# A change to a kernel

A Trainium2 kernel in raw Bass. Each change is traced through the code before it is run; then its result is given, and at the end why.

## The inputs

The reference program's inputs, by name, type and shape:

~~~text
L0_attn_x: float32 [16, 256, 128]
L0_attn_gamma_in: float32 [128]
L0_attn_Wq: float32 [128, 1024]
L0_attn_Wk: float32 [128, 1024]
L0_attn_Wv: float32 [128, 1024]
L0_attn_gnn_w: float32 [2, 64, 64]
L0_attn_gnn_b: float32 [2, 64]
L0_attn_lin_w: float32 [64, 64]
L0_attn_lin_b: float32 [64]
L0_attn_Wo: float32 [1024, 128]
L0_attn_gamma_out: float32 [128]
L0_ffn_norm_weight: float32 [128]
L0_ffn_router_weight: float32 [8, 128]
L0_ffn_gate_up_weight: float32 [8, 704, 128]
L0_ffn_down_weight: float32 [8, 128, 352]
L0_ffn_residual_alpha: float32 []
~~~

## The kernel

This version passes the check below. Parts that the changes do not touch are left out, as marked.

~~~python
# ... lines 1 to 3 stand in the diff
P = 128
BATCHES, TOKENS, DIM = 16, 256, 128
HEADS, DHEAD = 16, 64
PAIRS = HEADS // 2
DOUBLES = PAIRS // 2
TILES = TOKENS // P
HD = HEADS * DHEAD
ALL = BATCHES * TOKENS
EXPERTS, HID = 8, 352
CHOICES = 2
SIDE = TILES * CHOICES
EARLY = BATCHES - 2
ROOM = BATCHES * TILES
FIRST = EARLY * SIDE - EXPERTS
STEPS = BATCHES * SIDE + EXPERTS - 1
DONE = EARLY * SIDE + EXPERTS - 1
BINS = 2 * EXPERTS
RING = 8
CHUNK = 4
CHUNKS_OUT = BATCHES * TILES // CHUNK
CHUNKS_DONE = EARLY * TILES // CHUNK
ROWS = ALL * CHOICES
# ... lines 26 to 31 stand in the diff
EPS_LN, EPS_RMS = 1e-5, 1e-6
MASKED = -3.0e38
SCALE = DHEAD ** -0.5
f32, f32r, bf16, u32 = mybir.dt.float32, mybir.dt.float32r, mybir.dt.bfloat16, mybir.dt.uint32
ALU = mybir.AluOpType
ACT = mybir.ActivationFunctionType
X = mybir.AxisListType.X
assert SLOT_ROWS % (CLEAR * P) == 0 and RING % 2 == 0
class Signal:
    def __init__(self, sem, per):
        self.sem, self.per = sem, per
    def wait(self, engine, turn, k):
        engine.wait_ge(self.sem, turn * self.per + k)
def build_program(nc, x, wq, wk, wv, wvT, gnn_w, gnn_b, lin_wT, lin_b, wo, gamma_in, gamma_out,
                  norm_w, routerT, guT, downT, alpha, slots, pairs, out):
    ctx = ExitStack()
    attn = ExitStack()
    def sb(name, shape, dt=f32, where=ctx):
        return where.enter_context(nc.sbuf_tensor(name, shape, dt))
    def sem(name):
        return ctx.enter_context(nc.semaphore(name))
    with ctx:
        bank = [ctx.enter_context(nc.psum_tensor(f"bank{i}", [P, 512], f32)) for i in range(8)]
        x_all = sb("x_all", [P, BATCHES * TILES, DIM])
# ... lines 56 to 61 stand in the diff
        warm = sb("warm", [P, 1])
        rtT = sb("rtT", [P, EXPERTS])
        alph = sb("alph", [P, 1])
        lb = sb("lb", [P, 1])
        gin = sb("gin", [P, 1])
        yb = sb("yb", [P, 1])
        yT = sb("yT", [P, TOKENS])
# ... lines 69 to 74 left out
        z4 = sb("z4", [P, SIDE, ROW])
# ... lines 76 to 81 left out
        gap = sb("gap", [P, TILES])
        ratio = sb("ratio", [P, TILES])
# ... lines 84 to 86 left out
        eq_bf = sb("eq_bf", [P, SIDE + 1, EXPERTS], bf16)
# ... lines 88 to 91 left out
        place = sb("place", [P, SIDE, EXPERTS])
        pre_sb = sb("pre_sb", [P, SIDE + 1, EXPERTS])
        row_f = sb("row_f", [P, SIDE])
        row_now = sb("row_now", [P, SIDE], u32)
# ... lines 96 to 110 left out
        bin_tiles = sb("bin_tiles", [P, BINS])
        bin_start = sb("bin_start", [P, BINS + 1])
        bin_end = sb("bin_end", [P, BINS])
        bin_gap = sb("bin_gap", [P, BINS])
        bin_next = sb("bin_next", [P, BINS])
        step_f = sb("step_f", [P, 2, STEPS])
        step_expert = sb("step_expert", [P, STEPS], u32)
# ... lines 118 to 123 stand in the diff
        raw = at("raw", [P, 3, HD])
        wvt = at("wvt", [P, PAIRS, P])
        linT = at("linT", [P, P])
        maskf = at("maskf", [P, 2, 2, DHEAD], bf16)
        before_f = at("before_f", [P, P])
        w_hi = at("w_hi", [P, 2, HD], f32r)
        w_lo = at("w_lo", [P, 2, HD], f32r)
# ... lines 131 to 137 left out
        gt0 = at("gt0", [P, PAIRS, 2, TOKENS])
        gt1 = at("gt1", [P, PAIRS, 2, P])
        gvT = at("gvT", [P, 4, TOKENS])
        vT = at("vT", [P, PAIRS, TOKENS])
        aT = at("aT", [P, PAIRS, TOKENS])
# ... lines 143 to 148 left out
        wo_sb = at("wo_sb", [P, PAIRS, P])
# ... lines 150 to 153 left out
        lwo = at("lwo", [P, PAIRS, P])
# ... lines 155 to 170 left out
        raw_gu = sb("raw_gu", [P, 2, 2 * HID])
        dn = sb("dn", [P, EXPERTS, NC, DIM])
        gu_hi = sb("gu_hi", [P, EXPERTS, 2 * HID], f32r)
        ssg = sb("ssg", [P, 2, HID])
# ... lines 175 to 185 left out
        w_gu = [sem(f"w_gu{i}") for i in range(2)]
# ... lines 187 to 198 left out
        s_qk, a_qk = Signal(sem("s_qk"), PAIRS), Signal(sem("a_qk"), PAIRS)
        s_s = Signal(sem("s_s"), PAIRS)
        d_max = Signal(sem("d_max"), 2 * PAIRS)
        a_exp = Signal(sem("a_exp"), 2 * PAIRS)
        d_e = Signal(sem("d_e"), PAIRS)
        d_w = Signal(sem("d_w"), PAIRS)
        p_deg = Signal(sem("p_deg"), PAIRS)
        p_g = Signal(sem("p_g"), PAIRS)
        s_t, a_gt = Signal(sem("s_t"), PAIRS), Signal(sem("a_gt"), PAIRS)
        s_vt, a_vt = Signal(sem("s_vt"), 4), Signal(sem("a_vt"), 4)
        a_d = Signal(sem("a_d"), PAIRS)
        d_d = Signal(sem("d_d"), PAIRS)
        s_deg = Signal(sem("s_deg"), PAIRS)
        d_a = Signal(sem("d_a"), PAIRS)
# ... lines 213 to 216 left out
        a_f2, s_og = Signal(sem("a_f2"), DOUBLES), Signal(sem("s_og"), PAIRS)
# ... lines 218 to 222 left out
        s_lg, a_ratio = Signal(sem("s_lg"), 1), Signal(sem("a_ratio"), 1)
        d_ch = Signal(sem("d_ch"), 11)
        s_pre = Signal(sem("s_pre"), 1)
        d_pl = Signal(sem("d_pl"), 5)
        z_free = Signal(sem("z_free"), 16 * SIDE)
        w_clear, d_tab, d_pre, d_zt = sem("w_clear"), sem("d_tab"), sem("d_pre"), sem("d_zt")
        w_zin = [sem(f"w_zin{i}") for i in range(RING)]
        w_row = [sem(f"w_row{i}") for i in range(RING)]
        w_got = [sem(f"w_got{i}") for i in range(CHUNKS_OUT)]
        d_sum, p_sum, d_part, p_part = sem("d_sum"), sem("p_sum"), sem("d_part"), sem("p_part")
        s_tz, a_zh, d_zlo = Signal(sem("s_tz"), 1), Signal(sem("a_zh"), 1), Signal(sem("d_zlo"), 1)
# ... lines 234 to 240 stand in the diff
            return bass.ds(b * TILES, TILES)
        SMALL_ALL = 12 * 16
        FOLD_ALL = 6 * 16
        POWERS = (3, 9, 13)
        NORMED = 14
        GAP, ONE_HOT = 3, 7
        TABLE_FIRST, TABLE_REST = 16, 38
        LOGITS, PLACES = slice(0, TILES * EXPERTS), slice(0, (SIDE + 1) * EXPERTS)
        AUX_Z, AUX_LOGITS, AUX_PLACES = slice(P, 3 * P), slice(3 * P, 3 * P + TILES * EXPERTS), \
            slice(3 * P + TILES * EXPERTS, 3 * P + TILES * EXPERTS + (SIDE + 1) * EXPERTS)
# ... lines 251 to 265 left out
        def _(sp):
            xv = x.rearrange("(t p) d -> p t d", p=P)
            sp.dma_start(x_all[:, 0:TILES, :], xv[:, 0:TILES, :]).then_inc(w_x0, 16)
            sp.dma_start(raw[:, 0, :], wq).then_inc(w_raw[0], 16)
            sp.dma_start(raw[:, 1, :], wk).then_inc(w_raw[1], 16)
            sp.dma_start(gin[:, :], gamma_in).then_inc(w_gin, 16)
            sp.dma_start(raw[:, 2, :], wv).then_inc(w_raw[2], 16)
            sp.dma_start(wo_sb[:, :, :], wo.rearrange("(g p) d -> p g d", p=P)).then_inc(w_fold, 16)
            sp.dma_start(wvt[:, :, :], wvT.rearrange("(g p) d -> p g d", p=P)).then_inc(w_fold, 16)
            sp.wait_ge(k_pads, 1)
            for h in range(2):
                at_ = slice(h * DHEAD, (h + 1) * DHEAD)
                sp.dma_start(linT[at_, at_], lin_wT).then_inc(w_fold, 16)
                sp.dma_start(lb[at_, :], lin_b).then_inc(w_fold, 16)
            for h in range(2):
                at_ = slice(h * DHEAD, (h + 1) * DHEAD)
                for l in range(2):
                    sp.dma_start(gw[at_, l, at_], gnn_w[l]).then_inc(w_small, 16)
                    sp.dma_start(gb[at_, l:l + 1], gnn_b[l:l + 1, :].rearrange("o d -> d o")).then_inc(w_small, 16)
            for dst, src in ((normw[:, :], norm_w), (rtT[:, :], routerT),
                             (gout[:, :], gamma_out.to_broadcast([P, DIM])),
                             (alph[:, :], alpha.to_broadcast([P, 1]))):
                sp.dma_start(dst, src).then_inc(w_small, 16)
            sp.dma_start(x_all[:, TILES:, :], xv[:, TILES:, :]).then_inc(w_x, 16)
            sp.wait_ge(k_consts, 1)
            for r in range(0, SLOT_ROWS, CLEAR * P):
                sp.dma_start(slots[r:r + CLEAR * P, :].rearrange("(p r) d -> p (r d)", p=P),
                             zero[:, :]).then_inc(w_clear, 16)
            sp.wait_ge(k_low, 2)
            sp.wait_ge(k_vlow, 2)
            sp.wait_ge(k_casts, 2)
# ... lines 297 to 305 stand in the diff
            def fetch(k):
                t = slice(k * CHUNK, (k + 1) * CHUNK)
                sp.dma_start(got[:, t, :, :], pv[:, t, :, :]).then_inc(w_got[k], 16)
            def store(k):
                if k in BY_POOL:
                    sp.wait_ge(p_sum, BY_POOL.index(k) + 1)
                else:
                    sp.wait_ge(d_sum, sum(i not in BY_POOL for i in range(k)) + 1)
                t = slice(k * CHUNK, (k + 1) * CHUNK)
                sp.dma_start(ov[:, t, :], x_all[:, t, :]).then_inc(w_out, 16)
            def all_rows(j):
                for slot in range(RING):
                    sp.wait_ge(w_row[slot], 16 * used_before(j, slot))
            def load(j, row):
                if j >= RING:
                    sp.wait_ge(w_row[j % RING], 16 * (j // RING))
                sp.dma_start(zin[:, j % RING, :], slots[bass.ds(row, P), :]).then_inc(w_zin[j % RING], 16)
# ... lines 323 to 328 stand in the diff
                    z_free.wait(sp, BATCHES, 0)
                if j % RING == 0:
                    n = min(RING, STEPS - j)
                    sp.load(load_reg[:n], step_row[0:1, j:j + n])
                    rows = [sp.snap(r, min_val=0, max_val=SLOT_ROWS - P) for r in load_reg[:n]]
                load(j, rows[j % RING])
# ... lines 335 to 338 left out
                store(k)
            all_rows(STEPS)
            for k in range(CHUNKS_DONE, CHUNKS_OUT):
                fetch(k)
            for k in range(2, CHUNKS_OUT):
                store(k)
# ... lines 345 to 350 stand in the diff
            nc.gpsimd.memset(ident[:, :], 0.0)
            nc.gpsimd.memset(maskf[:, :, :, :], 0.0)
            nc.gpsimd.memset(pick[:, :, :], 0.0)
            nc.gpsimd.memset(idw[:, :], 0.0).then_inc(k_shape, 1)
            pool.wait_ge(k_shape, 1)
            nc.gpsimd.affine_select(out=ident[:, :], in_=ident[:, :], compare_op=ALU.not_equal, fill=1.0,
# ... lines 357 to 363 left out
            def low_values():
                pool.wait_ge(k_high, 3)
                for h in range(2):
                    cols = slice(h * 512, (h + 1) * 512)
                    nc.gpsimd.tensor_tensor(v_lo[:, cols], raw[:, 2, cols], v_hi[:, cols].bitcast(f32),
                                            ALU.subtract).then_inc(k_vlow, 1)
            def late_constants():
# ... lines 371 to 387 left out
                nc.gpsimd.iota(zero[:, :].rearrange("p (r d) -> p r d", d=ROW)[:, :, ID].bitcast(u32),
                               pattern=[[1, CLEAR]], base=ROWS, channel_multiplier=CLEAR)
# ... lines 390 to 396 left out
            def deviation(b, step, d_step):
                d_ln.wait(pool, b, d_step)
                nc.gpsimd.tensor_tensor(rstd[:, :], ve[:, :], half[:, 0:TILES], ALU.pow).then_inc(p_ln.sem, 1)
# ... lines 400 to 414 left out
            def token_power(p, i):
                d_st.wait(pool, p, POWERS[i])
                nc.gpsimd.tensor_tensor(rs4[:, :], ve4[:, :], half[:, :], ALU.pow).then_inc(p_st.sem, 1)
            def scatter(p, c):
                nc.gpsimd.indirect_dma_start(slots, bass.IndirectOffsetOnAxis(ap=row_now[:, c:c + 1], axis=0),
                                             z4[:, c, :], None).then_inc(z_free.sem, 16)
            def rows_out(j):
                d_zout.wait(pool, j, 1)
                nc.gpsimd.indirect_dma_start(
                    pairs, bass.IndirectOffsetOnAxis(ap=zin[:, j % RING, ID:ID + 1].bitcast(u32), axis=0),
                    zout[:, j % RING, :], None, bounds_check=ROWS - 1, oob_is_err=False).then_inc(w_row[j % RING], 16)
            def total(k, n):
                t = slice(k * CHUNK, (k + 1) * CHUNK)
                pool.wait_ge(w_got[k], 16)
                nc.gpsimd.tensor_tensor(got[:, t, 0, :], got[:, t, 0, :], got[:, t, 1, :], ALU.add).then_inc(p_part, 1)
# ... lines 430 to 439 stand in the diff
                degrees(b, 0)
                degrees(b, 1)
                graph(b, 2)
                degrees(b, 2)
                graph(b, 3)
                graph(b, 4)
# ... lines 446 to 453 left out
                graph(b, 5)
                if routed is not None:
                    for c in range(SIDE):
                        scatter(routed, c)
                degrees(b, 5)
                graph(b, 6)
# ... lines 460 to 482 stand in the diff
            deviation(0, 1, 7)
            low_values()
            late_constants()
            batch(0, None, None, 1)
            p_deg.wait(pool, 0, PAIRS)
            p_ln.wait(pool, 1, 2)
            pool.wait_ge(k_low, 2)
            pool.wait_ge(k_vlow, 2)
            pool.wait_ge(k_casts, 2)
            pool.wait_ge(k_fold, 3)
# ... lines 493 to 519 stand in the diff
            for n, k in enumerate(BY_POOL):
                total(k, n)
        @block.tensor
        def _(pe):
            def product(o, st, mo, first, last, **more):
                nc_mm = nc.tensor.matmul
                return nc_mm(o, st, mo, start=first, stop=last, **more)
# ... lines 527 to 538 left out
            def folded_rest():
                pe.wait_ge(k_kept, 2)
                for g in range(PAIRS):
                    product(bank[7][:, 0:P], wvt[:, g, :], wo_sb[:, g, :], g == 0, g == PAIRS - 1)
                for g in range(PAIRS):
                    mm = product(bank[7][:, P:P + 1], wo_sb[:, g, :], lb[:, :], g == 0, g == PAIRS - 1)
                mm.then_inc(k_fold, 1)
            def x_transposed(b, earlier):
                d_ln.wait(pe, b, 8)
                if earlier is not None:
                    a_exp.wait(pe, earlier, 2 * PAIRS - 1)
# ... lines 550 to 552 left out
            def values(b, c, earlier):
                t, h = c % 2, c // 2
                if c == 0:
# ... lines 556 to 559 left out
                    else:
                        a_gt.wait(pe, earlier, PAIRS)
                        d_z2.wait(pe, earlier, DOUBLES)
                if c == 1 and earlier is not None:
                    a_gt.wait(pe, earlier, PAIRS)
                    a_g1.wait(pe, earlier, DOUBLES)
                if c == 2 and earlier is not None:
                    a_d.wait(pe, earlier, PAIRS)
# ... lines 568 to 572 left out
            def queries_keys(b, n, earlier=None):
# ... lines 574 to 582 left out
                product3(bank[0][:, TOKENS:], w_hi[:, 1, cols], w_lo[:, 1, cols],
                         xt_hi[:, :], xt_lo[:, :]).then_inc(s_qk.sem, 1)
            def scores(b, n, before=None, routed=None):
# ... lines 586 to 589 left out
                if n == 1 and routed is not None:
                    d_ch.wait(pe, routed, 1)
# ... lines 592 to 654 left out
            def layer1(b, d):
                if isinstance(b, int) and b == 0 and d == 0:
                    pe.wait_ge(w_small, SMALL_ALL)
                a_d.wait(pe, b, 2 * d + 2)
                if d == 0:
                    a_qk.wait(pe, b, PAIRS)
# ... lines 661 to 666 left out
            def layer2_in(b, d):
                a_f1.wait(pe, b, d + 1)
                if L2_IN_BANKS[d] in (3, 4):
                    a_gt.wait(pe, b, PAIRS)
# ... lines 671 to 675 left out
            def layer2(b, d):
                a_g1.wait(pe, b, d + 1)
                if L2_BANKS[d] in (3, 4):
                    a_gt.wait(pe, b, PAIRS)
# ... lines 680 to 693 left out
            def output_graph(b, n):
                a_f2.wait(pe, b, n // 2 + 1)
                product(bank[7][:, 0:TOKENS], lwo[:, n, :],
                        f2T[:, n // 2 % 2, n % 2 * TOKENS:(n % 2 + 1) * TOKENS], False, False).then_inc(s_og.sem, 1)
            def output_attended(b, n):
                d_a.wait(pe, b, n + 1)
                mm = product(bank[7][:, 0:TOKENS], wo_sb[:, n, :], aT[:, n, :], False, n == PAIRS - 1)
                if n == PAIRS - 1:
                    mm.then_inc(s_y.sem, 1)
            def batch(b, before, routed, after):
# ... lines 704 to 715 left out
                if before is not None:
                    output_graph(before, 4)
                values_transposed(b, 2)
                if before is not None:
                    output_attended(before, 4)
                    output_graph(before, 5)
# ... lines 722 to 727 left out
                if before is not None:
                    output_attended(before, 5)
                    output_graph(before, 6)
# ... lines 731 to 733 left out
                if before is not None:
                    output_graph(before, 7)
# ... lines 736 to 738 left out
                if before is not None:
                    output_attended(before, 6)
                degrees(b, 0)
                if before is not None:
                    output_attended(before, 7)
# ... lines 744 to 761 left out
                output_attended(b, 0)
# ... lines 763 to 766 left out
                output_attended(b, 1)
# ... lines 768 to 777 left out
                output_attended(b, 2)
# ... lines 779 to 787 left out
                output_graph(b, 0)
                output_graph(b, 1)
                output_attended(b, 3)
                layer2_in(b, 2)
                layer1(b, 3)
                output_graph(b, 2)
# ... lines 794 to 802 left out
                output_graph(b, 3)
# ... lines 804 to 812 left out
            def logits(p, o):
                if isinstance(p, int) and p == BATCHES - 1:
# ... lines 815 to 820 left out
            def places(p, o, free=None):
                d_ch.wait(pe, p, ONE_HOT)
# ... lines 823 to 826 left out
                for c in range(SIDE):
                    mm = product(o[:, c + 1:, :], ones_bf[:, :],
                                 eq_bf[:, c:c + 1, :].to_broadcast([P, SIDE - c, EXPERTS]), False, c == SIDE - 1,
# ... lines 830 to 835 left out
            def slots_transposed(j):
                pe.wait_ge(w_zin[j % RING], 16 * (j // RING + 1))
                nc.tensor.transpose(bank[4][:, 0:P], zin[:, j % RING, 0:DIM], ident[:, :]).then_inc(s_tz.sem, 1)
            def sorted_gate_up(j, e):
# ... lines 840 to 842 left out
                def half_of(w, part):
                    return w[:, bass.ds(e, 1), part * HID:(part + 1) * HID].rearrange("p o h -> p (o h)")
                for part in range(2):
                    mm = product3(bank[2 * part + j % 2][:, 0:HID], sz_hi[:, j % 2, :], sz_lo[:, j % 2, :],
                                  half_of(gu_hi, part), half_of(gu_lo, part))
# ... lines 848 to 867 left out
            def sorted_down(j, e):
                a_ht.wait(pe, j, 1)
                if j >= 1:
                    d_zout.wait(pe, j - 1, 1)
                routed(j)
                for c in range(NC):
# ... lines 874 to 889 stand in the diff
                    if live(j):
                        sorted_gate_up(j, expert[j])
                    if live(j + 1):
                        d_zlo.wait(pe, j + 1, 1)
                        if j + 1 == FIRST:
# ... lines 895 to 902 stand in the diff
                    if live(j + 1):
                        expert[j + 1] = load_expert(j + 1)
                    if live(j - 1):
                        hidden_transposed(j - 1)
            pe.wait_ge(k_ident, 1)
            x_transposed(0, None)
            pe.wait_ge(k_low, 2)
            queries_keys(0, 0)
            values(0, 0, None)
            queries_keys(0, 1)
            pe.wait_ge(k_casts, 1)
            batch(0, None, None, 1)
            batch(1, 0, None, 2)
# ... lines 916 to 929 stand in the diff
        def _(act):
            def copy(o, i, **more):
                return nc.scalar.activation(o, i, ACT.Copy, **more)
            def high_weights():
                for n, o, scale in ((0, w_hi[:, 0, :], 1.0), (1, w_hi[:, 1, :], SCALE), (2, v_hi[:, :], 1.0)):
                    act.wait_ge(w_raw[n], 16)
                    copy(o, raw[:, n, :], scale=scale).then_inc(k_high, 1)
            def folded_lin(part):
                act.wait_ge(k_fold, part + 1)
                copy(lwo[:, 4 * part:4 * part + 4, :],
                     bank[7][:, :].rearrange("p (g n) -> p g n", g=4)).then_inc(k_kept, 1)
            def x_high(b):
                s_xt.wait(act, b, 1)
                copy(xt_hi[:, :], bank[6][:, 0:TOKENS], scale=gin[:, :]).then_inc(a_xt.sem, 1)
            def values(b, c):
                s_v.wait(act, b, c + 1)
                t, h = c % 2, c // 2
                copy(vnat[:, t, h * 512:(h + 1) * 512], bank[VALUE_BANKS[c]][:, :]).then_inc(a_v.sem, 1)
            def queries_keys(b, n):
                s_qk.wait(act, b, n + 1)
                copy(qk[:, n % 2, :], bank[0][:, :]).then_inc(a_qk.sem, 1)
# ... lines 951 to 960 left out
            def values_transposed(b, i):
                s_vt.wait(act, b, i + 1)
                copy(vT[:, 2 * i:2 * i + 2, :],
                     bank[TURNED_BANKS[i]][:, :].rearrange("p (n i) -> p n i", n=2)).then_inc(a_vt.sem, 1)
            def graph(b, n):
                s_t.wait(act, b, n + 1)
                copy(gt0[:, n, :, :], bank[3][:, :].rearrange("p (a i) -> p a i", a=2))
                copy(gt1[:, n, :, :], bank[4][:, 0:2 * P].rearrange("p (a i) -> p a i", a=2)).then_inc(a_gt.sem, 1)
            def mixed_values(b, n):
# ... lines 970 to 972 left out
                copy(gvT[:, n % 4, :], bank[5][:, MIX]).then_inc(a_d.sem, 1)
            def gelu1(b, d):
                if isinstance(b, int) and b == 0 and d == 0:
# ... lines 976 to 981 left out
            def layer2_in(b, d):
                s_g1.wait(act, b, d + 1)
                if d >= 2:
                    s_h2.wait(act, b, d - 1)
                copy(g1[:, d % 2, :, :, :],
                     bank[L2_IN_BANKS[d]][:, :].rearrange("p (m t d) -> p m t d", m=2, t=TILES)).then_inc(a_g1.sem, 1)
            def gelu2(b, d):
                d_z2.wait(act, b, d + 1)
                if d >= 2:
# ... lines 991 to 996 stand in the diff
                exps(b, 0, 1)
                queries_keys(b, 2)
                values(b, 2)
                exps(b, 1, 0)
                values(b, 3)
                queries_keys(b, 3)
# ... lines 1003 to 1009 left out
                if routed is not None:
                    shares_ratio(routed)
# ... lines 1012 to 1029 left out
                queries_keys(b, 7)
                graph(b, 3)
                exps(b, 6, 0)
                exps(b, 6, 1)
                mixed_values(b, 2)
                graph(b, 4)
                exps(b, 7, 0)
# ... lines 1037 to 1046 stand in the diff
                graph(b, 7)
# ... lines 1048 to 1059 stand in the diff
                    queries_keys(after, 0)
                if before is not None:
                    tokens_transposed(before, bank[6])
                if after is not None:
                    queries_keys(after, 1)
                gelu2(b, 3)
                if after is not None:
                    values(after, 0)
            def tokens_transposed(p, o):
                s_zt.wait(act, p, 1)
                copy(zT[:, :], o[:, 0:TOKENS], scale=normw[:, :]).then_inc(a_zt.sem, 1)
            def shares_ratio(p):
                d_ch.wait(act, p, GAP)
                nc.scalar.activation(ratio[:, :], gap[:, :], ACT.Exp, scale=-1.0).then_inc(a_ratio.sem, 1)
            def slots_high(j):
# ... lines 1075 to 1077 left out
                copy(sz_hi[:, j % 2, :], bank[4][:, 0:P], scale=normw[:, :]).then_inc(a_zh.sem, 1)
            def silu(j):
                s_gu.wait(act, 2 * j, 1)
                if j >= 2:
                    d_hid.wait(act, j - 2, 1)
                nc.scalar.activation(ssg[:, j % 2, :], bank[j % 2][:, 0:HID], ACT.Silu).then_inc(a_silu.sem, 1)
            def hidden_transposed(j):
                s_ht.wait(act, j, 1)
                if j >= 2:
                    s_down.wait(act, j - 2, 1)
# ... lines 1088 to 1093 stand in the diff
                    if live(j):
                        silu(j)
                    if live(j + 2):
# ... lines 1097 to 1106 stand in the diff
            act.wait_ge(w_gin, 16)
            x_high(0)
            queries_keys(0, 0)
            values(0, 0)
            queries_keys(0, 1)
            batch(0, None, None, 1)
            batch(1, 0, None, 2)
            with act.Fori(2, BATCHES - 1) as b:
# ... lines 1115 to 1118 left out
        def _(dve):
            V = nc.vector
            def low_weights(n):
                dve.wait_ge(k_high, n + 1)
                V.scalar_tensor_tensor(w_lo[:, n, :], raw[:, n, :], (1.0, SCALE)[n], w_hi[:, n, :].bitcast(f32),
                                       ALU.mult, ALU.subtract).then_inc(k_low, 1)
# ... lines 1125 to 1138 left out
            def folded_values():
# ... lines 1140 to 1143 left out
                V.tensor_tensor(cy_lo[:, :], bank[7][:, 0:P], cy_hi[:, :].bitcast(f32),
                                ALU.subtract).then_inc(k_cy, 1)
# ... lines 1146 to 1163 left out
            def normalise(b, step, power, o, src):
                p_ln.wait(dve, b, power)
                for t in range(TILES):
                    done = V.tensor_scalar(o[:, t, :], src(t), mv_[:, t, 0:1], rstd[:, t:t + 1],
                                           ALU.subtract, ALU.mult)
                done.then_inc(d_ln.sem, 1)
            def x_tile(b):
                return lambda t: x_all[:, bass.ds(b * TILES + t, 1), :].rearrange("p o d -> p (o d)")
# ... lines 1172 to 1185 left out
            def x_low(b):
                a_xt.wait(dve, b, 1)
                V.scalar_tensor_tensor(xt_lo[:, :], bank[6][:, 0:TOKENS], gin[:, :],
                                       xt_hi[:, :].bitcast(f32), ALU.mult, ALU.subtract).then_inc(d_xt.sem, 1)
# ... lines 1190 to 1214 left out
            def difference(b, n):
                s_deg.wait(dve, b, n + 1)
                V.tensor_tensor(dT[:, :], bank[5][:, MIX], vT[:, n, :], ALU.subtract).then_inc(d_d.sem, 1)
# ... lines 1218 to 1220 left out
            def output_bias(b):
                s_y.wait(dve, b, 1)
                V.tensor_scalar(yT[:, :], bank[7][:, 0:TOKENS], yb[:, :], None, ALU.add).then_inc(d_yT.sem, 1)
# ... lines 1224 to 1231 left out
                V.tensor_tensor(z1[:, d % 2, :].rearrange("p (n i) -> p n i", n=2),
                                bank[L1_BANK][:, :].rearrange("p (n i) -> p n i", n=2), vT[:, 2 * d:2 * d + 2, :],
                                ALU.add).then_inc(d_z1.sem, 1)
            def layer2_out(b, d):
                s_h2.wait(dve, b, d + 1)
                if d >= 2:
# ... lines 1238 to 1248 stand in the diff
                if routed is not None:
                    take_logits(routed, bank[6][:, LOGITS])
                if before is None:
                    small_weights()
                    dve.wait_ge(w_x, 16)
                if after is not None:
# ... lines 1255 to 1278 left out
                if before is not None:
                    output_bias(before)
# ... lines 1281 to 1325 left out
                if before is not None:
                    norm_tokens(before, 2)
                if after is not None:
                    norm_step(after, 4)
                if before is not None:
                    norm_tokens(before, 3)
# ... lines 1332 to 1340 stand in the diff
                if after is not None:
                    norm_step(after, 5)
                if before is not None:
                    norm_tokens(before, 5)
                layer1_out(b, 2)
# ... lines 1346 to 1354 stand in the diff
                    table_first(2)
                difference(b, 7)
                attended(b, 7)
                if before is not None:
                    norm_tokens(before, 7)
                    norm_tokens(before, 8)
                    norm_tokens(before, 9)
                layer1_out(b, 3)
                if after is not None:
                    x_low(after)
                if before is not None:
# ... lines 1366 to 1381 stand in the diff
                def __init__(self, steps, turn, n):
                    self.steps, self.turn, self.n = steps, turn, n
                def done(self, ins):
                    self.n += 1
                    ins.then_inc(self.steps.sem, 1)
                def ready(self):
# ... lines 1388 to 1390 left out
            def norm_tokens(p, step):
                now = tokens(p)
                x1 = x_all[:, now, :]
                def tile(whole, t):
                    return whole[:, bass.ds(p * TILES + t, 1), :].rearrange("p o d -> p (o d)")
# ... lines 1396 to 1412 left out
                def normalised(src, s, power):
                    p_st.wait(dve, p, power)
                    for t in range(TILES):
                        last = V.tensor_scalar(t4[:, t, :], src(t), mv4[:, t, 0:1], rs4[:, t:t + 1],
                                               ALU.subtract, ALU.mult)
# ... lines 1418 to 1467 left out
            def take_logits(p, o):
                s_lg.wait(dve, p, 1)
                Steps(d_ch, p, 0).done(V.tensor_copy(lg[:, :, :], o.rearrange("p (t e) -> p t e", t=TILES)))
            def choose(p, part):
                if part == 0:
                    s = Steps(d_ch, p, 1)
# ... lines 1474 to 1478 left out
                    s.done(V.tensor_tensor(gap[:, :], top[:, :, 0], top[:, :, 1], ALU.subtract))
# ... lines 1480 to 1482 left out
                elif part == 'index':
                    s = Steps(d_ch, p, 3)
# ... lines 1485 to 1489 left out
                elif part == 'hot':
                    s = Steps(d_ch, p, 5)
# ... lines 1492 to 1497 left out
                    s.done(V.tensor_copy(eq_bf[:, 0:SIDE, :], eq[:, :, :, :].rearrange("p r t e -> p (r t) e")))
                    assert s.n == ONE_HOT
                else:
                    def w(r):
                        return z4[:, r * TILES:(r + 1) * TILES, SHARE]
                    a_ratio.wait(dve, p, 1)
                    s = Steps(d_ch, p, 7)
                    s.done(V.tensor_scalar(ratio1[:, :], ratio[:, :], 1.0, None, ALU.add))
# ... lines 1506 to 1510 left out
                    s.done(V.tensor_tensor(w(1), w(0), ratio[:, :], ALU.mult))
                    assert s.n == d_ch.per
# ... lines 1513 to 1515 left out
            def place_tokens(p, part):
                if part == 0:
                    dve.wait_ge(d_pre, p + 1)
                    s = Steps(d_pl, p, 0)
                    s.done(V.tensor_tensor(place[:, :, :], pre_sb[:, 0:SIDE, :],
                                           next_row[:, :].unsqueeze(1).to_broadcast([P, SIDE, EXPERTS]), ALU.add))
# ... lines 1522 to 1524 left out
                    s.done(V.tensor_tensor(next_row[:, :], next_row[:, :], pre_sb[:, SIDE, :], ALU.add))
# ... lines 1526 to 1532 left out
            class Table:
# ... lines 1534 to 1546 left out
                def counts(self):
                    self.ready()
                    self.then(V.tensor_tensor(used[:, :], next_row[:, :], first_row[:, :], ALU.subtract))
                    self.ready()
            REST = STEPS - FIRST
            def table_first(i):
# ... lines 1553 to 1587 left out
                if i == 4:
# ... lines 1589 to 1591 left out
                    t.then(V.tensor_tensor(used[:, :], last_step[:, :], tiles_full[:, :], ALU.subtract))
                    assert t.n == TABLE_FIRST
            def table_rest(i):
# ... lines 1595 to 1597 left out
                if i == 0:
# ... lines 1599 to 1604 left out
                    t.then(V.tensor_tensor(bin_tiles[:, early], tiles_early[:, :], done[:, :], ALU.subtract))
# ... lines 1606 to 1617 left out
                if i == 3:
                    t = Table(TABLE_FIRST + 9)
                    t.ready()
                    t.then(V.tensor_tensor(bin_tiles[:, late], tiles_all[:, :], tiles_early[:, :], ALU.subtract))
# ... lines 1622 to 1626 left out
                if i == 4:
# ... lines 1628 to 1631 left out
                    t.then(V.tensor_tensor(bin_gap[:, :], bin_start[:, 1:], bin_start[:, 0:BINS], ALU.subtract))
                    t.ready()
                    t.then(V.tensor_tensor(bin_gap[:, :], bin_gap[:, :], bin_tiles[:, :], ALU.subtract))
# ... lines 1635 to 1657 left out
            def slots_low(j):
                a_zh.wait(dve, j, 1)
                V.scalar_tensor_tensor(sz_lo[:, j % 2, :], bank[4][:, 0:P], normw[:, :],
                                       sz_hi[:, j % 2, :].bitcast(f32), ALU.mult, ALU.subtract).then_inc(d_zlo.sem, 1)
            def sorted_hidden(j):
# ... lines 1663 to 1666 left out
                V.tensor_tensor(shid[:, j % 2, 0:HID], bank[2 + j % 2][:, 0:HID], ssg[:, j % 2, :],
                                ALU.mult).then_inc(d_hid.sem, 1)
            def slots_out(j):
# ... lines 1670 to 1672 left out
                V.tensor_scalar(zout[:, j % RING, :], bank[7][:, 0:DIM], zin[:, j % RING, SHARE:SHARE + 1], None,
# ... lines 1674 to 1702 left out
                    table_rest(j - 29)
            def total(k, n):
                t = slice(k * CHUNK, (k + 1) * CHUNK)
                dve.wait_ge(w_got[k], 16)
                V.tensor_tensor(got[:, t, 0, :], got[:, t, 0, :], got[:, t, 1, :], ALU.add).then_inc(d_part, 1)
                dve.wait_ge(d_part, n + 1)
                V.tensor_tensor(x_all[:, t, :], x_all[:, t, :], got[:, t, 0, :], ALU.add).then_inc(d_sum, 1)
# ... lines 1710 to 1723 stand in the diff
                        taken_from_bank(j - 2)
                        slots_out(j - 2)
                    routed(j)
            dve.wait_ge(w_x0, 16)
            for i in range(5):
                norm_step(0, i)
# ... lines 1730 to 1739 left out
            with dve.Fori(2, BATCHES - 1) as b:
# ... lines 1741 to 1745 left out
def kernel(**inputs):
    import numpy as np
    import concourse.bacc as bacc
    from concourse.bass_utils import run_bass_kernel_spmd
    a = {n[3:]: np.asarray(v) for n, v in inputs.items()}
    given = dict(
# ... lines 1752 to 1755 left out
        routerT=a["ffn_router_weight"].T, guT=a["ffn_gate_up_weight"].transpose(0, 2, 1),
# ... lines 1757 to 1760 left out
    slots = nc.dram_tensor("slots", (SLOT_ROWS, ROW), f32, kind="Internal").ap()
    pairs = nc.dram_tensor("pairs", (ROWS + CLEAR * P, DIM), f32, kind="Internal").ap()
# ... lines 1763 to 1766 left out
~~~

## The check

Each version is built for the chip and then run in the instruction-level simulator with its race detector on. The run must end, and the outputs must be finite and agree with the reference within bounds. A version can fail by a data race, a semaphore race, a deadlock, NaN or inf, wrong values, a read of memory that it has not written, or a refusal by the build. The simulator fills memory that was never written with NaN and refuses most reads of bytes that still belong to an earlier tile. The race detector takes semaphore waits and drains, with what follows from them, as order. Queue order serves between TensorE's matmuls and transposes, except in the row-tile case below; on another engine it does not order a compute instruction's write after an earlier compute instruction's read, whatever the distance. It also counts as data races, when nothing orders them, two engines on one PSUM bank and 32-partition quadrant, reads included; two matmuls from different row tiles of one tiling mode into one bank and quadrant; and two Pool instructions in which different Q7 cores both read or both write the same 16 partitions, the cores being counted from each operand's start partition. A wait on an engine's compute instruction covers its earlier compute instructions. Most reads of SBUF or PSUM bytes last written under another tensor's name are refused, padding included.

## Change 1, to the kernel above

~~~diff
--- before.py
+++ after.py
@@ -1,3 +1,4 @@
+import math
 from contextlib import ExitStack
 import concourse.bass as bass
 from concourse import mybir
@@ -26,6 +27,8 @@
 ROW = DIM + 2
 ID, SHARE = DIM, DIM + 1
 CLEAR = 8
+PART = 2 * HID // (BATCHES - 2)
+WIDE = 2 * HID - (BATCHES - 3) * PART
 SLOT_ROWS = (EXPERTS * ROOM + EXPERTS) * P
 CHUNKS = [(c, min(P, HID - c)) for c in range(0, HID, P)]
 NC = len(CHUNKS)
@@ -56,6 +59,7 @@
         y_now = sb("y_now", [P, TILES, DIM])
         ident = sb("ident", [P, P])
         half = sb("half", [P, TILES])
+        inv_e = sb("inv_e", [P, TILES])
         gout = sb("gout", [P, DIM])
         normw = sb("normw", [P, 1])
         hold = sb("hold", [P, 2])
@@ -118,6 +122,9 @@
         step_row = sb("step_row", [P, STEPS], u32)
         zin = sb("zin", [P, RING, ROW])
         gu_lo = sb("gu_lo", [P, EXPERTS, 2 * HID], f32r)
+        zin_flat = zin[:, :, :].rearrange("p r d -> p (r d)")
+        gu_part = zin_flat[:, 0:EXPERTS * WIDE].rearrange("p (e h) -> p e h", e=EXPERTS)
+        gu_top = zin_flat[:, EXPERTS * WIDE:2 * EXPERTS * WIDE].bitcast(f32r).rearrange("p (e h) -> p e h", e=EXPERTS)
         zero = gu_lo[:, :, :].rearrange("p e h -> p (e h)")[:, 0:CLEAR * ROW].bitcast(f32)
         def at(name, shape, dt=f32):
             return sb(name, shape, dt, attn)
@@ -234,7 +241,8 @@
         s_gu, a_silu, d_hid = Signal(sem("s_gu"), 1), Signal(sem("a_silu"), 1), Signal(sem("d_hid"), 1)
         s_ht, a_ht = Signal(sem("s_ht"), 1), Signal(sem("a_ht"), 1)
         s_down, d_zout = Signal(sem("s_down"), 1), Signal(sem("d_zout"), 1)
-        k_gu_hi, k_gu_lo, w_out = sem("k_gu_hi"), sem("k_gu_lo"), sem("w_out")
+        k_gu_hi, w_out = sem("k_gu_hi"), sem("w_out")
+        w_part, a_top, p_low = Signal(sem("w_part"), 16), Signal(sem("a_top"), 1), Signal(sem("p_low"), 1)
         def xt(t):
             return slice(t * P, (t + 1) * P)
         def tokens(b):
@@ -297,9 +305,17 @@
             sp.wait_ge(k_fold, 3)
             for c, (at_, n) in enumerate(CHUNKS):
                 sp.dma_start(dn[0:n, :, c, :], downT[:, at_:at_ + n, :].rearrange("e p d -> p e d")).then_inc(w_dn, 16)
-            for e in range(EXPERTS):
-                if e >= 2:
-                    sp.wait_ge(k_gu_lo, e - 1)
+            for e in range(2):
+                sp.dma_start(raw_gu[:, e, :], guT[e]).then_inc(w_gu[e], 16)
+            def part_load(b):
+                sp.dma_start(gu_part, guT[:, :, bass.ds((b - 1) * PART, WIDE)].rearrange("e p h -> p e h")).then_inc(
+                    w_part.sem, 16)
+            part_load(1)
+            with sp.Fori(2, BATCHES - 1) as b:
+                p_low.wait(sp, b - 1, 0)
+                part_load(b)
+            for e in range(2, EXPERTS):
+                sp.wait_ge(k_gu_hi, e - 1)
                 sp.dma_start(raw_gu[:, e % 2, :], guT[e]).then_inc(w_gu[e % 2], 16)
             ov = out.rearrange("(t p) d -> p t d", p=P)
             pv = pairs[0:ROWS, :].rearrange("(t p c) d -> p t c d", p=P, c=CHOICES)
@@ -323,6 +339,7 @@
             load_reg = [sp.alloc_register(f"load_row{i}") for i in range(RING)]
             for j in range(STEPS):
                 if j == 0:
+                    p_low.wait(sp, BATCHES - 2, 0)
                     sp.wait_ge(d_tab, TABLE_FIRST)
                 if j == FIRST:
                     sp.wait_ge(d_tab, TABLE_REST)
@@ -345,6 +362,7 @@
             sp.wait_ge(w_out, 16 * CHUNKS_OUT)
         @block.gpsimd
         def _(pool):
+            nc.gpsimd.memset(inv_e[:, :], math.exp(-1.0))
             nc.gpsimd.memset(half[:, :], -0.5).then_inc(k_half, 1)
             nc.gpsimd.memset(gw[:, :, :], 0.0)
             nc.gpsimd.memset(linT[:, :], 0.0).then_inc(k_pads, 1)
@@ -430,10 +448,15 @@
                 pool.wait_ge(p_part, n + 1)
                 nc.gpsimd.tensor_tensor(x_all[:, t, :], x_all[:, t, :], got[:, t, 0, :], ALU.add).then_inc(p_sum, 1)
                 pool.wait_ge(p_sum, n + 1)
-            def gate_up_low(e):
-                pool.wait_ge(k_gu_hi, e + 1)
-                nc.gpsimd.tensor_tensor(gu_lo[:, e, :], raw_gu[:, e % 2, :], gu_hi[:, e, :].bitcast(f32),
-                                        ALU.subtract).then_inc(k_gu_lo, 1)
+            def gate_up_low(b):
+                if isinstance(b, int):
+                    pool.wait_ge(w_clear, 16 * (SLOT_ROWS // (CLEAR * P)))
+                a_top.wait(pool, b, 0)
+                nc.gpsimd.tensor_tensor(gu_lo[:, :, bass.ds((b - 1) * PART, WIDE)], gu_part, gu_top.bitcast(f32),
+                                        ALU.subtract).then_inc(p_low.sem, 1)
+            def shares_ratio(p):
+                d_ch.wait(pool, p, GAP)
+                nc.gpsimd.tensor_tensor(ratio[:, :], inv_e[:, :], gap[:, :], ALU.pow).then_inc(a_ratio.sem, 1)
             def batch(b, before, routed, after):
                 graph(b, 0)
                 graph(b, 1)
@@ -460,23 +483,16 @@
                 degrees(b, 6)
                 graph(b, 7)
                 degrees(b, 7)
+                if before is not None and after is not None:
+                    gate_up_low(b)
                 if after is not None:
                     deviation(after, 1, 7)
-                if after is None:
-                    for e in range(0, 2):
-                        gate_up_low(e)
                 if before is not None:
                     token_power(before, 1)
                 if routed is not None:
                     z_free.wait(pool, routed, z_free.per)
-                if after is None:
-                    for e in range(2, 4):
-                        gate_up_low(e)
                 if before is not None:
                     token_power(before, 2)
-                if after is None:
-                    for e in range(4, EXPERTS):
-                        gate_up_low(e)
             pool.wait_ge(k_half, 1)
             deviation(0, 0, 3)
             more_constants()
@@ -493,27 +509,28 @@
             nc.gpsimd.memset(dn[CHUNKS[-1][1]:P, :, NC - 1, :], 0.0).then_inc(k_dn0, 1)
             pool.wait_ge(k_dn0, 1)
             batch(1, 0, None, 2)
-            pool.wait_ge(w_clear, 16 * (SLOT_ROWS // (CLEAR * P)))
             with pool.Fori(2, BATCHES - 1) as b:
                 batch(b, b - 1, b - 2, b + 1)
             batch(BATCHES - 1, BATCHES - 2, BATCHES - 3, None)
             p, last = BATCHES - 2, BATCHES - 1
             for j in range(STEPS + 2):
-                if j == 8:
+                if j == 3:
+                    shares_ratio(p)
+                if j == 24:
+                    shares_ratio(last)
+                if j in (8, 10, 12, 14):
                     d_pl.wait(pool, p, 5)
-                    for c in range(SIDE):
-                        scatter(p, c)
+                    scatter(p, (j - 8) // 2)
                 if j == 9:
                     token_power(last, 0)
-                if j == 14:
+                if j == 15:
                     token_power(last, 1)
                 if j == 18:
                     z_free.wait(pool, last, 0)
                     token_power(last, 2)
-                if j == 29:
+                if j in (29, 31, 33, 35):
                     d_pl.wait(pool, last, 5)
-                    for c in range(SIDE):
-                        scatter(last, c)
+                    scatter(last, (j - 29) // 2)
                 if live(j - 2):
                     rows_out(j - 2)
             d_st.wait(pool, last, 11)
@@ -874,16 +891,27 @@
                     mm = product(bank[7][:, 0:DIM], shT[:, j % 2, c, :],
                                  dn[:, bass.ds(e, 1), c, :].rearrange("p o d -> p (o d)"), c == 0, c == NC - 1)
                 mm.then_inc(s_down.sem, 1)
+            def output_rest():
+                output_attended(BATCHES - 1, 4)
+                output_attended(BATCHES - 1, 5)
+                output_attended(BATCHES - 1, 6)
+                output_graph(BATCHES - 1, 4)
+                output_graph(BATCHES - 1, 5)
+                output_graph(BATCHES - 1, 6)
+                output_graph(BATCHES - 1, 7)
+                output_attended(BATCHES - 1, PAIRS - 1)
             def sorted_stage():
                 last = BATCHES - 1
                 expert = {0: load_expert(0)}
                 slots_transposed(0)
+                output_rest()
                 d_zlo.wait(pe, 0, 1)
                 slots_transposed(1)
                 d_z1.wait(pe, last, DOUBLES)
                 a_g1.wait(pe, last, DOUBLES)
                 d_z2.wait(pe, last, DOUBLES)
-                pe.wait_ge(k_gu_lo, EXPERTS)
+                p_low.wait(pe, BATCHES - 2, 0)
+                pe.wait_ge(k_gu_hi, EXPERTS)
                 pe.wait_ge(w_dn, 16 * NC)
                 pe.wait_ge(k_dn0, 1)
                 for j in range(STEPS + 2):
@@ -895,8 +923,9 @@
                             pe.wait_ge(d_tab, TABLE_REST)
                     if live(j + 2):
                         slots_transposed(j + 2)
-                    if j == 0:
+                    if j == 1:
                         output_natural(last)
+                    if j == 2:
                         d_y.wait(pe, last, 1)
                     if live(j - 2):
                         sorted_down(j - 2, expert[j - 2])
@@ -916,14 +945,6 @@
             with pe.Fori(2, BATCHES - 1) as b:
                 batch(b, b - 1, b - 2, b + 1)
             batch(BATCHES - 1, BATCHES - 2, BATCHES - 3, None)
-            output_attended(BATCHES - 1, 4)
-            output_attended(BATCHES - 1, 5)
-            output_attended(BATCHES - 1, 6)
-            output_graph(BATCHES - 1, 4)
-            output_graph(BATCHES - 1, 5)
-            output_graph(BATCHES - 1, 6)
-            output_graph(BATCHES - 1, 7)
-            output_attended(BATCHES - 1, PAIRS - 1)
             pe.wait_ge(d_tab, TABLE_FIRST)
             sorted_stage()
         @block.scalar
@@ -991,6 +1012,14 @@
                     s_og.wait(act, b, 2 * d - 2)
                 nc.scalar.activation(f2T[:, d % 2, :], z2[:, d % 2, :], ACT.Gelu,
                                      bias=gb[:, 1:2]).then_inc(a_f2.sem, 1)
+            def gate_up_top(b):
+                w_part.wait(act, b, 0)
+                copy(gu_top, gu_part).then_inc(a_top.sem, 1)
+            def gate_up_high(e):
+                act.wait_ge(w_gu[e % 2], 16 * (e // 2 + 1))
+                if e == 0:
+                    s_qk.wait(act, BATCHES - 1, PAIRS)
+                copy(gu_hi[:, e, :], raw_gu[:, e % 2, :]).then_inc(k_gu_hi, 1)
             def batch(b, before, routed, after):
                 exps(b, 0, 0)
                 values(b, 1)
@@ -1037,10 +1066,18 @@
                 exps(b, 7, 1)
                 mixed_values(b, 3)
                 gelu1(b, 0)
+                if after is None:
+                    gate_up_high(0)
+                    gate_up_high(1)
+                if before is not None and after is not None:
+                    gate_up_top(b)
                 graph(b, 5)
                 mixed_values(b, 4)
                 layer2_in(b, 0)
                 gelu1(b, 1)
+                if after is None:
+                    gate_up_high(2)
+                    gate_up_high(3)
                 mixed_values(b, 5)
                 graph(b, 6)
                 layer2_in(b, 1)
@@ -1048,12 +1085,18 @@
                 mixed_values(b, 6)
                 gelu2(b, 0)
                 gelu1(b, 2)
+                if after is None:
+                    gate_up_high(4)
+                    gate_up_high(5)
                 gelu2(b, 1)
                 mixed_values(b, 7)
                 if after is not None:
                     x_high(after)
                 layer2_in(b, 2)
                 gelu1(b, 3)
+                if after is None:
+                    gate_up_high(6)
+                    gate_up_high(7)
                 layer2_in(b, 3)
                 gelu2(b, 2)
                 if after is not None:
@@ -1088,6 +1131,7 @@
                 copy(shT[:, j % 2, :, :],
                      bank[5 + j % 2][:, 0:NC * P].rearrange("p (c n) -> p c n", c=NC)).then_inc(a_ht.sem, 1)
             def sorted_stage():
+                nc.scalar.activation(warm[:, :], half[:, 0:1], ACT.Silu)
                 slots_high(0)
                 slots_high(1)
                 for j in range(STEPS + 1):
@@ -1097,10 +1141,6 @@
                         slots_high(j + 2)
                     if live(j - 1):
                         hidden_transposed(j - 1)
-                    if j == 3:
-                        shares_ratio(BATCHES - 2)
-                    if j == 24:
-                        shares_ratio(BATCHES - 1)
             act.wait_ge(k_half, 1)
             copy(warm[:, :], half[:, 0:1])
             high_weights()
@@ -1238,11 +1278,6 @@
                     a_f2.wait(dve, b, d - 1)
                 V.tensor_tensor(z2[:, d % 2, :], bank[L2_BANKS[d]][:, :], f1T[:, d % 2, :],
                                 ALU.add).then_inc(d_z2.sem, 1)
-            def gate_up_high(e):
-                dve.wait_ge(w_gu[e % 2], 16 * (e // 2 + 1))
-                if e == 0:
-                    s_qk.wait(dve, BATCHES - 1, PAIRS)
-                V.tensor_copy(gu_hi[:, e, :], raw_gu[:, e % 2, :]).then_inc(k_gu_hi, 1)
             def batch(b, before, routed, after):
                 maxima(b, 0, 0)
                 maxima(b, 0, 1)
@@ -1332,9 +1367,6 @@
                     norm_tokens(before, 4)
                 layer2_out(b, 0)
                 if after is None:
-                    gate_up_high(0)
-                    gate_up_high(1)
-                if after is None:
                     table_first(0)
                 difference(b, 6)
                 attended(b, 6)
@@ -1346,9 +1378,6 @@
                 if before is not None:
                     norm_tokens(before, 6)
                 layer2_out(b, 1)
-                if after is None:
-                    gate_up_high(2)
-                    gate_up_high(3)
                 if after is None:
                     table_first(1)
                 if after is None:
@@ -1366,16 +1395,10 @@
                     norm_tokens(before, 10)
                 layer2_out(b, 2)
                 if after is None:
-                    gate_up_high(4)
-                    gate_up_high(5)
-                if after is None:
                     table_first(3)
                 if before is not None:
                     norm_tokens(before, 11)
                 layer2_out(b, 3)
-                if after is None:
-                    gate_up_high(6)
-                    gate_up_high(7)
                 if after is None:
                     table_first(4)
             class Steps:
@@ -1710,14 +1733,14 @@
             def sorted_stage():
                 V.memset(shid[:, :, HID:], 0.0)
                 slots_low(0)
+                output_bias(BATCHES - 1)
                 slots_low(1)
-                output_bias(BATCHES - 1)
                 for j in range(STEPS + 2):
                     if live(j):
                         sorted_hidden(j)
                     if live(j + 2):
                         slots_low(j + 2)
-                    if j == 0:
+                    if j == 1:
                         output_kept(BATCHES - 1)
                     if live(j - 2):
                         s_down.wait(dve, j - 2, 1)
~~~

### Trace

1. Hunks in order.
- Constants: PART = 704 // 14 = 50, WIDE = 704 - 13*50 = 54. New `inv_e` [P, 2].
- `gu_part` and `gu_top` are views of `zin`; `k_gu_lo` gives way to `w_part`, `a_top`, `p_low`.
- SP: loads experts 0 and 1, then fourteen slices, then experts 2..7 against `k_gu_hi`; step 0 also waits on `p_low`.
- Pool: memsets `inv_e`, `gate_up_low(b)` runs in batches 1..14, `shares_ratio` by pow, scatters spread over steps, `token_power(last, 1)` goes from j=14 to 15.
- PE: `output_rest` moves behind `slots_transposed(0)`; `output_natural` goes to j=1, the `d_y` wait to j=2.
- ACT: gains `gate_up_top` and `gate_up_high`, a Silu on `warm`, and loses the two late ratios.
- DVE: loses `gate_up_high`; `output_bias` goes before `slots_low(1)`, `output_kept` to j=1.

2. Sizes of the views. `zin` has 8*130 = 1040 words per partition; `gu_part` takes 0..431 and `gu_top` 432..863. Slices start at (b-1)*50: b=1 covers 0..53, b=7 covers 300..353, b=14 covers 650..703. All 704 columns are covered, with 4 columns written twice by neighbours. All accesses go under the names `zin` and `gu_lo`.

3. Does the slice chain run and stay ordered? b=1: SP loads, `w_part` 16; ACT waits 1*16, copies, `a_top` 1; Pool waits 1, subtracts, `p_low` 1. b=2: SP `p_low.wait(sp, b - 1, 0)` needs 1, so Pool's read of both views and ACT's read are finished before the DMA overwrites `gu_part`. ACT's rewrite of `gu_top` follows `w_part` 32, hence `p_low` 1. b=14: SP needs 13, ACT needs 224, Pool needs 14. The doubled columns are ordered by the same chain. Batches 0 and 15 fail `before is not None and after is not None` on both engines, so the count ends at 14 = BATCHES-2. One slice DMA is in flight at a time, so `w_part` has no mixed increments.

4. `zero` lies in the first 1040 words of `gu_lo`. Does Pool's first subtraction overwrite the source of the clear DMAs? `isinstance(b, int)` holds for b=1, where Pool waits for all `w_clear` increments. That also keeps the removed wait ahead of the first scatter, which occurs in batch 2.

5. Reuse of `zin` as the ring. SP at j=0 waits `p_low` 14 before `load(0)`, which means ACT and Pool are done with both views. PE reads `zin` only after `w_zin`.

6. `gu_hi`. ACT waits `w_gu[e % 2]` at 16*(e//2+1). SP for e=2 needs `k_gu_hi` 1, the copy of e=0; e=7 needs 6, the copy of e=5. Only ACT reads `raw_gu` now, so this covers reuse. A cycle? ACT at `gate_up_high(2)` needs SP past its loop, which needs `p_low` 13 from batch 13 and nothing from batch 15. PE waits `k_gu_hi` 8 and `p_low` 14 before the first gate/up product. Both high parts are ACT Copy into f32r, so high and low parts agree.

7. What lies beneath `gu_hi`? If allocation after the attention stack restarts at `raw`, it begins at 5632+12288 = 17920 bytes, the address of `w_hi`, and reaches 40448: `w_hi`, `w_lo`, and 6144 bytes of left-out tensors. The old guard `s_qk.wait(..., BATCHES - 1, PAIRS)` moved along; ACT in addition stands after `exps(b, 7, 1)`, so score products have been read too. The lines 131 to 137 are not shown; nothing printed is contradicted.

8. `output_rest` now reads `aT`, `lwo`, `wo_sb`, `f2T` after `slots_transposed(0)`, while ACT and DVE may write `sz_hi[0]`, `sz_lo[0]`. Do these overlay? The printed attention order puts gt0, gt1, gvT and vT (36864 bytes) between the left-out group and `aT`, so `aT` starts at least at 71168 plus that group. The later tensors up to `ssg` end at 43264; `shid`, `shT`, `sz_*`, `zout` add about 12 KiB. Even with a 32 KiB `got` first they end near 88 KB, below `aT` once the group holds about 17 KB, which values, x, qk and vnat would plausibly make. The declaration lines are left out, so this stays a small doubt.

9. Can `output_rest` starve what precedes it? PE first needs `d_tab` TABLE_FIRST, issued by DVE after `layer2_out(b, 3)`. That needs `a_f2` of depth 2; ACT `gelu2(b, 3)` needs `s_og` 4, and PE issues output graphs 0..3 inside the batch. No dependence on 4..7. Then DVE: `slots_low(0)` needs `s_tz` 0, `output_bias` needs `s_y` from `output_rest`, `slots_low(1)` follows; PE issues transpose 0, rest, then waits `d_zlo` 0. No cycle. Bank 7 is not touched by transpose 0, which uses bank 4.

10. PE j=1 order: gate/up 1, `d_zlo` 2 (DVE j=0), transpose 3, `output_natural`. DVE j=1 takes `slots_low(3)` and then `output_kept`. PE j=2 waits `d_y` before `sorted_down(0)`, the first later write of bank 7. Only hidden transpose 0 in bank 5, gate/up 2 in banks 0 and 2 and transpose 4 in bank 4 intervene. The body of `output_natural` is left out; the placement of the wait fits bank 7.

11. Ratio. `inv_e` ** `gap` is exp(-gap); operand order follows `rstd = ve ** half`. `k_half` covers the earlier `inv_e` memset. ACT increments `a_ratio` for 0..13, Pool for 14 and 15. Pool's wait at 14*11+3 follows all of turn 13's d_ch steps, hence DVE's wait and last read of `ratio`. No increment overtakes a wait.

12. Deadlock by Pool's position? At j=3 Pool needs `rows_out(0)`, thus `d_zout` 0, DVE j=2. ACT's old place at j=3 followed `hidden_transposed(2)`, which PE issues after `sorted_down(1)`, itself waiting `d_zout` 0. The requirement is the same. At j=24 both need `d_zout` 21. Pool j=15 for `token_power(last, 1)` needs `d_zout` 12, DVE j=14; DVE's consumer line is left out, and a consumer at or before `slots_out(12)` would hang. Nothing printed shows one.

13. Scatters at 8..14 precede the `z_free` wait at 18, and those at 29..35 precede SP's full wait at FIRST = 48. `z4` of turn 14 is held until the wait at 18. The Silu write of `warm` follows the early copy through many `k_high` chains, and `half` is initialised.

14. Weighing. The riskiest new access is the slice traffic in `zin`, closed by `p_low.wait(sp, b - 1, 0)` and by the wait at SP step 0. Remaining doubt lies in unseen overlays and DVE's consumer position. The expected outcome is a pass.

Verdict before the run: it passes the check (chance of passing: 75 in 100).

### Result

The version passed the check. It also gave the right result on a Trainium2 chip.

## Why change 1 passed

A near version read memory that it had not written, or went out of bounds:

~~~text
RuntimeError: Attempt to read data for sbuf tensor gu_lo (id: 72) accessed memory that's partially uninitialized
~~~

From that version to this one:

~~~diff
--- before.py
+++ after.py
@@ -29,4 +29,5 @@
 CLEAR = 8
 PART = 2 * HID // (BATCHES - 2)
+WIDE = 2 * HID - (BATCHES - 3) * PART
 SLOT_ROWS = (EXPERTS * ROOM + EXPERTS) * P
 CHUNKS = [(c, min(P, HID - c)) for c in range(0, HID, P)]
@@ -123,6 +124,6 @@
         gu_lo = sb("gu_lo", [P, EXPERTS, 2 * HID], f32r)
         zin_flat = zin[:, :, :].rearrange("p r d -> p (r d)")
-        gu_part = zin_flat[:, 0:EXPERTS * PART].rearrange("p (e h) -> p e h", e=EXPERTS)
-        gu_top = zin_flat[:, EXPERTS * PART:2 * EXPERTS * PART].bitcast(f32r).rearrange("p (e h) -> p e h", e=EXPERTS)
+        gu_part = zin_flat[:, 0:EXPERTS * WIDE].rearrange("p (e h) -> p e h", e=EXPERTS)
+        gu_top = zin_flat[:, EXPERTS * WIDE:2 * EXPERTS * WIDE].bitcast(f32r).rearrange("p (e h) -> p e h", e=EXPERTS)
         zero = gu_lo[:, :, :].rearrange("p e h -> p (e h)")[:, 0:CLEAR * ROW].bitcast(f32)
         def at(name, shape, dt=f32):
@@ -308,5 +309,5 @@
                 sp.dma_start(raw_gu[:, e, :], guT[e]).then_inc(w_gu[e], 16)
             def part_load(b):
-                sp.dma_start(gu_part, guT[:, :, bass.ds((b - 1) * PART, PART)].rearrange("e p h -> p e h")).then_inc(
+                sp.dma_start(gu_part, guT[:, :, bass.ds((b - 1) * PART, WIDE)].rearrange("e p h -> p e h")).then_inc(
                     w_part.sem, 16)
             part_load(1)
@@ -452,5 +453,5 @@
                     pool.wait_ge(w_clear, 16 * (SLOT_ROWS // (CLEAR * P)))
                 a_top.wait(pool, b, 0)
-                nc.gpsimd.tensor_tensor(gu_lo[:, :, bass.ds((b - 1) * PART, PART)], gu_part, gu_top.bitcast(f32),
+                nc.gpsimd.tensor_tensor(gu_lo[:, :, bass.ds((b - 1) * PART, WIDE)], gu_part, gu_top.bitcast(f32),
                                         ALU.subtract).then_inc(p_low.sem, 1)
             def shares_ratio(p):
~~~

The easiest place to break is column coverage. `gu_lo` has 704 columns per expert, and `PART = 2 * HID // (BATCHES - 2)` is 704 // 14 = 50. In the near version, fourteen slices of 50 write columns 0 to 699 and leave 700 to 703 without their low part. `zero` covers only the first 1040 words of `gu_lo`, that is expert 0 and columns 0 to 335 of expert 1. It therefore gives nothing to the last four columns of experts 1 to 7.

`product3` reads whole halves of 352 columns through `half_of(gu_lo, part)`. The message names `gu_lo` as "partially uninitialized". It does not name the reader, which is likely this matmul.

`WIDE = 2 * HID - (BATCHES - 3) * PART` is 704 - 650 = 54. Slices still start at `(b - 1) * PART`, so the last covers 650 to 703, and neighbours rewrite four shared columns with the same values. The views take 2 * 8 * 54 = 864 of the 1040 words of `zin`. `p_low.wait(sp, b - 1, 0)` orders each reload after the subtraction, and the wait at step 0 protects the ring.

The rule is the check's: every byte that a matmul reads must have been written. This version passed in the simulator and on the chip; the near version's chip behaviour is not run.

The trace in hindsight. Step 2 decided it: starts at (b-1)*50, width 54, "b=14 covers 650..703", so all 704 columns are written. That is the gap in the near version. Steps 3 to 5 close the order of the slices.

Step 14 ranked the `zin` traffic above coverage, though the near run shows coverage was the place that broke.

Step 8 guessed at undeclared sizes for the overlay beneath `aT`, step 7 rested partly on lines 131 to 137, step 10 on the unseen body of `output_natural`, and step 12 on an unseen consumer. The passing run settles these doubts for the checker, and the chip result agrees.

To carry over. When a bulk conversion is cut into equal slices by integer division, multiply slice count by width and compare it with the full extent that the consumer reads.
